# A change to a kernel

A Trainium2 kernel in raw Bass. Each change is traced through the code before it is run; then its result is given, and at the end why.

## The inputs

The reference program's inputs, by name, type and shape:

~~~text
L0_attn_x: float32 [8, 512, 128]
L0_attn_Wq: float32 [128, 128]
L0_attn_bq: float32 [128]
L0_attn_Wk: float32 [128, 128]
L0_attn_bk: float32 [128]
L0_attn_Wv: float32 [128, 128]
L0_attn_bv: float32 [128]
L0_attn_Wo: float32 [128, 128]
L0_attn_bo: float32 [128]
L0_ffn_Wg: float32 [128, 16]
L0_ffn_bg: float32 [16]
L0_ffn_W1: float32 [16, 128, 512]
L0_ffn_b1: float32 [16, 512]
L0_ffn_W2: float32 [16, 512, 128]
L0_ffn_b2: float32 [16, 128]
L1_attn_W_qkv: float32 [384, 128]
L1_ffn_Wq: float32 [128, 128]
L1_ffn_bq: float32 [128]
L1_ffn_Wk: float32 [128, 128]
L1_ffn_bk: float32 [128]
L1_ffn_Wv: float32 [128, 128]
L1_ffn_bv: float32 [128]
L1_ffn_Wo: float32 [128, 128]
L1_ffn_bo: float32 [128]
L1_ffn_router_w: float32 [128, 1]
L1_ffn_router_b: float32 [1]
L1_ffn_W1: float32 [4, 128, 512]
L1_ffn_b1: float32 [4, 512]
L1_ffn_W2: float32 [4, 512, 128]
L1_ffn_b2: float32 [4, 128]
L1_ffn_ln1_g: float32 [128]
L1_ffn_ln1_b: float32 [128]
L1_ffn_ln2_g: float32 [128]
L1_ffn_ln2_b: float32 [128]
~~~

## The kernel

This version passes the check below. Parts that the changes do not touch are left out, as marked.

~~~python
from contextlib import ExitStack
import concourse.bass as bass
from concourse import mybir
ALU = mybir.AluOpType
ACT = mybir.ActivationFunctionType
AX = mybir.AxisListType.X
F32 = mybir.dt.float32
F16 = mybir.dt.float16
I32 = mybir.dt.int32
ds = bass.ds
P = 128
B = 8
S = 512
D = 128
N = B * S
T = S // P
NT = N // P
H = 512
HC = H // P
E0 = 16
CAP = N // E0
E1 = 4
# ... lines 23 to 28 stand in the diff
REGION = N + PAIR
ROWS1 = 3 * REGION + U1 * PAIR
FILLS = 18
NH = 16
DH = D // NH
G = 4
EPS = 1e-5
SCALE_H = float(DH) ** -0.5
WP = H + HC * D + HC + D
WCOL = {}
at = 0
for name, width in (("ident", D), ("q0", D), ("k0", D), ("bq0", 1),
                    ("v0", D), ("o0", D), ("g0", E0), ("q1", D), ("k1", D), ("v1", D), ("qh", D), ("kh", D), ("vh", D),
                    ("oh", D), ("gauss", S), ("bk0", 1), ("bv0", 1), ("bvh", 1)):
    WCOL[name] = (at, at + width)
    at += width
WTOT = at
WFIRST = WCOL["bq0"][1]
RCOL = {}
at = 0
for name, width in (("bo0", D), ("bg0", T * E0), ("rev0", E0), ("boh", D), ("g1", D), ("b1", D),
                    ("g2", D), ("b2", D), ("rw", D), ("bqh", D), ("bkh", D), ("rb", 1), ("iota", P), ("iota256", U1), ("tile", NT), ("place", 1)):
# ... lines 51 to 53 left out
CCOL = {"ident": 0, "tri": D, "ones": 2 * D}
CTOT = 3 * D
VPAD = 16
def build(nc, x_in, w_in, r_in, c_in, pack0_in, pack1_in, out):
    slots0 = nc.dram_tensor("slots0", (N, D), F32).ap()
    y0 = nc.dram_tensor("expert_rows0", (N, D), F32).ap()
    slots1 = nc.dram_tensor("slots1", (ROWS1, RW), F32).ap()
    ctx = ExitStack()
    with ctx:
        def sb(name, shape, dt=F32):
            return ctx.enter_context(nc.sbuf_tensor(name, shape, dt))
# ... lines 65 to 67 left out
        bank = [psum[:, i * 512:(i + 1) * 512] for i in range(8)]
# ... lines 69 to 71 left out
        x_rows = sb("x_rows", [P, NT, RW])
# ... lines 73 to 79 left out
        def W(name):
            return w_all[:, WCOL[name][0]:WCOL[name][1]]
        def R(name):
            return r_all[:, RCOL[name][0]:RCOL[name][1]]
        def C(name):
            return c_all[:, CCOL[name]:CCOL[name] + D]
        def xt(i, of=x_all):
            return x_rows[:, i, of:of + D]
        def x4(i, of=x_all):
            return x_rows[:, i * T:(i + 1) * T, of:of + D]
        def bank3(i, a, b):
            return bank[i][:, 0:a * b].rearrange("p (a b) -> p a b", a=a)
        def bcast(ap, n):
            return ap.unsqueeze(2).broadcast_to([P, ap.shape[1], n])
# ... lines 94 to 101 left out
        xn = sb("xn", [P, T, D])
# ... lines 103 to 120 left out
        held = sb("held", [P, 2 * T, E1])
        oh = sb("oh", [P, NT, E0], F16)
        one = {n: sb("r_" + n, [P, NT]) for n in
               ("lmax", "lsum", "ginv", "gate", "best", "pos", "late", "at", "col", "key", "keyf", "gt",
                "ef")}
        oni = {n: sb("ri_" + n, [P, NT], I32) for n in ("key", "floor", "e")}
        shared = sb("shared", [P, 4 * 4 * S])
        ptm = shared[:, :].rearrange("p (r j n) -> p r j n", r=4, j=4)
        wx = shared[:, 0:NX * WP].rearrange("p (s w) -> p s w", s=NX)
        otm = sb("otm", [P, 2, S])
        toti = sb("toti", [P, E1], I32)
        pairs = sb("pairs", [P, E1])
        starts = sb("starts", [P, E1])
        which = sb("which", [P, 3, U1])
        esum = sb("esum", [P, U1])
        e_of = sb("e_of", [P, U1], I32)
        off_of = sb("off_of", [P, U1], I32)
# ... lines 138 to 144 stand in the diff
        yo = sb("yo", [P, NX, 2, D])
# ... lines 146 to 152 stand in the diff
        ve1 = sb("ve1", [P, 2, 2])
        rs1 = sb("rs1", [P, 2, 2])
        qrows = sb("qrows", [P, 2, G, T, D], F16)
        krows = sb("krows", [P, G, T, D], F16)
        ks = sb("ks", [P, 2, G, T, P], F16)
        qs1 = sb("qs1", [P, 2, G, T, P], F16)
        qs2 = sb("qs2", [P, 2, S], F16)
        vh = sb("vh", [P, 2, VPAD + T * NH * 32])
        rch = sb("rch", [P, T, NH])
        ath = sb("ath", [P, T, D])
        atT = sb("atT", [P, 2, PAIR])
        def by_group(ap, t):
            return ap.rearrange("p (g t c) -> p g t c", g=G, t=T)[:, :, t, :]
        class Signals(dict):
            def __init__(self, phase):
                self.phase = phase
            def __missing__(self, name):
# ... lines 170 to 174 left out
        ready = sem("constants_set")
# ... lines 176 to 188 left out
        GL = Signals("gate0")
        X0 = Signals("exp0")
        X1 = Signals("exp1")
        F = Signals("norm1")
# ... lines 193 to 199 left out
        def normalised(p, s, b, dst, mean, var_e, r):
            nc.gpsimd.tensor_tensor(dst, x4(b), mean.broadcast_to([P, T, D]), ALU.subtract)
            lines["gpsimd"](nc.gpsimd.tensor_tensor(r, var_e, neg_half[:, 0:T], ALU.pow))
            nc.gpsimd.tensor_tensor(dst, dst, bcast(r, D), ALU.mult).then_inc(s["xn"], 1)
        def attn_sp(sp, s, src, behind=lambda: None):
            def body(it, first, last):
                if not first:
                    sp.wait_ge(s["x_loaded"], 16 * it)
                sp.dma_start(x4(it), src[ds(it * S, S), :].rearrange("(t p) d -> p t d", p=P)
# ... lines 209 to 217 left out
        def one_head_pe(pe, s, layer, out_product):
            gated = out_product
            def gate_turn(b):
                pe.wait_ge(GL["xn"], b + 1)
                for t in range(T):
                    ins = nc.tensor.transpose(bank[3][:, t * P:(t + 1) * P], xt(b * T + t, s_all), W("ident"))
                ins.then_inc(GL["xT_ps"], 1)
            def gate_logits(b):
                pe.wait_ge(GL["xT"], b + 1)
                for t in range(T):
                    ins = nc.tensor.matmul(bank[3][:, t * E0:(t + 1) * E0], xgT[:, b % 2, t * P:(t + 1) * P], W("g0"),
                                           start=True, stop=True)
                ins.then_inc(GL["lg_ps"], 1)
            def gate_ranks(b):
# ... lines 232 to 236 left out
                for t in range(T - 1):
                    nc.tensor.matmul(ranks[:, t + 1:, :], C("ones"),
                                     oh[:, b * T + t, :].unsqueeze(1).broadcast_to([P, T - 1 - t, E0]),
                                     start=False, stop=False, skip_group_check=True)
                ins = nc.tensor.matmul(ranks, C("ones"), ohs[:, b, :].unsqueeze(1).broadcast_to([P, T, E0]),
                                       start=False, stop=True)
                ins.then_inc(GL["rank_ps"], 1)
            def transposes(it, first):
                pe.wait_ge(s["xn"], it + 1)
# ... lines 246 to 249 left out
                for t in range(T):
                    ins = nc.tensor.transpose(bank[0][:, t * P:(t + 1) * P], xn[:, t, :], W("ident"))
                ins.then_inc(s["xT_ps"], 1)
            def queries_keys(it, start):
# ... lines 254 to 256 left out
                nc.tensor.matmul(bank[1][:, :], W("q0") if gated else wqk[:, :], xnT[:, :], start=True, stop=True
# ... lines 258 to 262 left out
                nc.tensor.matmul(bank[2][:, :], W("k0"), xnT[:, :], start=True, stop=True).then_inc(s["k_ps"], 1)
            def head_turn():
                pe.wait_ge(M["xn"], 1)
                for t in range(T):
                    ins = nc.tensor.transpose(bank[3][:, t * P:(t + 1) * P], xh[:, t, :], W("ident"))
                ins.then_inc(s["hx_ps"], 1)
            def head_product(name):
                pe.wait_ge(s["hx"], 1)
                for t in range(T):
                    ins = nc.tensor.matmul(by_group(bank[3], t), hx[:, t * P:(t + 1) * P], W(name + "h"),
                                           start=True, stop=True)
                ins.then_inc(s["h" + name + "_ps"], 1)
            def values(it):
# ... lines 276 to 281 left out
                rows_of(xnT, wvo[:, :] if gated else W("v" + layer))
# ... lines 283 to 298 left out
            def turn(it, t, early):
# ... lines 300 to 304 left out
                for c in range(T):
                    ins = nc.tensor.transpose(bank[6 + t % 2][:, c * P:(c + 1) * P],
                                              pr[:, t % 2, c * P:(c + 1) * P], W("ident"))
# ... lines 308 to 353 left out
            if gated:
                pe.wait_ge(consts, 48)
                nc.tensor.matmul(bank[7][:, 0:D], W("bvh").broadcast_to([P, P]), W("oh"), start=True, stop=True)
                nc.tensor.matmul(bank[7][:, D:2 * D], W("q1"), W("k1"), start=True, stop=True).then_inc(C1["fold_ps"], 1)
                nc.tensor.matmul(bank[5][:, 0:D], W("v0"), W("o0"), start=True, stop=True)
                nc.tensor.matmul(bank[5][:, D:2 * D], W("bv0").broadcast_to([P, P]), W("o0"), start=True, stop=True
# ... lines 360 to 373 left out
        def one_head_act(act, s, bq, bv):
            gated = bv is not None
            def gate_turned(b):
                act.wait_ge(GL["xT_ps"], b + 1)
# ... lines 378 to 383 left out
            def x_copy(it, start=False):
                act.wait_ge(s["xT_ps"], it + 1)
# ... lines 386 to 388 left out
            def q_copy(it):
                act.wait_ge(s["q_ps"], it + 1)
                nc.scalar.activation(qT[:, :], bank[1][:, :], ACT.Identity, bias=bq,
                                     scale=1.0 if gated else float(D) ** -0.5).then_inc(s["q"], 1)
# ... lines 393 to 438 left out
        def one_head_dve(v, s, bk, mask):
            gated = mask is not None
            then = lines["vector"]
            def logits(b):
                part = slice(b * T, (b + 1) * T)
                v.wait_ge(GL["lg_ps"], b + 1)
                nc.vector.tensor_tensor(lg[:, b % 2, :, :], bank3(3, T, E0), R("bg0").rearrange("p (t e) -> p t e", t=T),
# ... lines 446 to 450 left out
            def choice(b):
                part = slice(b * T, (b + 1) * T)
                rev = R("rev0").unsqueeze(1).broadcast_to([P, T, E0])
# ... lines 454 to 459 left out
            def place(b):
                part = slice(b * T, (b + 1) * T)
                v.wait_ge(GL["rank_ps"], b + 1)
                nc.vector.tensor_tensor(wide[0][:, b % 2, :, :], ranks, oh[:, part, :], ALU.mult).then_inc(GL["pos"], 1)
                v.wait_ge(GL["pos"], b + 1)
                then(nc.vector.tensor_reduce(one["pos"][:, part], wide[0][:, b % 2, :, :], AX, ALU.add))
                nc.vector.tensor_scalar(one["late"][:, part], one["pos"][:, part], float(CAP), None, ALU.is_ge)
                then(nc.vector.scalar_tensor_tensor(out=one["at"][:, part], in0=one["best"][:, part], scalar=-float(CAP),
                                                    in1=one["pos"][:, part], op0=ALU.mult, op1=ALU.add))
                then(nc.vector.scalar_tensor_tensor(out=one["col"][:, part], in0=one["late"][:, part], scalar=float(PAD),
                                                    in1=one["at"][:, part], op0=ALU.mult, op1=ALU.add))
                nc.vector.tensor_scalar(slot_all[:, part], one["col"][:, part], float(N), None, ALU.add
                                        ).then_inc(GL["slot"], 1)
                then(nc.vector.tensor_reduce(ohsum[:, :], oh[:, part, :].rearrange("p t e -> p e t"), AX, ALU.add))
                nc.vector.tensor_tensor(ohs[:, b + 1, :], ohs[:, b, :], ohsum[:, :], ALU.add).then_inc(GL["ohs"], 1)
                v.wait_ge(GL["ex"], b + 1)
                then(nc.vector.tensor_reduce(one["lsum"][:, part], wide[2][:, b % 2, :, :], AX, ALU.add))
                then(nc.vector.reciprocal(one["ginv"][:, part], one["lsum"][:, part]))
                then(nc.vector.scalar_tensor_tensor(out=one["gate"][:, part], in0=one["late"][:, part], scalar=0.5,
                                                    in1=one["ginv"][:, part], op0=ALU.is_lt, op1=ALU.mult))
# ... lines 480 to 505 left out
            def statistics(it):
# ... lines 507 to 512 left out
                if it >= 2:
                    v.wait_ge(s["xn"], it - 1)
                ln_stats(v, s, it)
            def new_statistics(it):
# ... lines 517 to 523 left out
                if mask is None:
                    v.wait_ge(s["mv2"], it + 1)
                    nc.vector.tensor_copy(mv_all[:, ds(it * T, T), :], mv2[:, :, :]).then_inc(s["mv_all"], 1)
            def body(it, first, more):
# ... lines 528 to 534 left out
                if gated and it >= 3:
                    place(it - 3)
# ... lines 537 to 555 left out
            if not gated:
                v.wait_ge(s["rstd"], 1)
                v.wait_ge(s["stats"], 1)
                for t in range(T):
                    ins = nc.vector.tensor_scalar(xn[:, t, :], xt(t), mv[:, 0, t, 0:1], rstd[:, t:t + 1],
                                                  ALU.subtract, ALU.mult)
                ins.then_inc(s["xn"], 1)
            statistics(1)
            if gated:
# ... lines 565 to 567 left out
                nc.vector.tensor_tensor(R("boh"), bank[7][:, 0:D], R("boh"), ALU.add).then_inc(C1["fold"], 1)
                for k in range(RW - 2 * D):
                    nc.vector.tensor_scalar(x_rows[:, :, 2 * D + k], R("tile"), float(P), R("place"), ALU.mult, ALU.add
                                            ).then_inc(C1["ids"], 1)
                v.wait_ge(A["wvo_ps"], 1)
                nc.vector.tensor_tensor(R("bo0"), bank[5][:, D:2 * D], R("bo0"), ALU.add)
# ... lines 574 to 577 left out
            if gated:
                place(B - 3)
            final(B - 1, 2)
            final(B - 1, 3)
            if gated:
                v.wait_ge(GL["xn"], B - 1)
            new_statistics(B - 1)
            if gated:
# ... lines 586 to 591 left out
                ins.then_inc(GL["xn"], 1)
                logits(B - 2)
                choice(B - 2)
                place(B - 2)
                logits(B - 1)
                choice(B - 1)
                place(B - 1)
        def one_head_pool(p, s, bo, heads_ready=None):
            def norm(it, first):
                p.wait_ge(s["stats"], it + 1)
                if not first:
                    p.wait_ge(s["xT_ps"], it)
                lines["gpsimd"](nc.gpsimd.tensor_tensor(var_eps[:, :], mv[:, it % 2, :, 1], eps[:, 0:T], ALU.add))
                normalised(p, s, it, xn[:, :, :], mv[:, it % 2, :, 0:1], var_eps[:, :], rstd[:, :])
            def gate_rows(b):
                p.wait_ge(s["mv2"], b + 1)
                lines["gpsimd"](nc.gpsimd.tensor_tensor(var2[:, :], mv2[:, :, 1], eps[:, 0:T], ALU.add))
                normalised(p, GL, b, x4(b, s_all), mv2[:, :, 0:1], var2[:, :], rstd2[:, :])
            def dispatch(b):
                p.wait_ge(GL["slot"], b + 1)
                p.wait_ge(GL["fill"], 32)
                for i in range(b * T, (b + 1) * T):
                    nc.gpsimd.indirect_dma_start(
                        out=slots0, out_offset=bass.IndirectOffsetOnAxis(ap=slot_all[:, i:i + 1], axis=0),
                        in_=xt(i, s_all), in_offset=None, bounds_check=N - 1, oob_is_err=False
                    ).then_inc(GL["disp"], 16)
            def collect(b):
                for i in range(b * T, (b + 1) * T):
                    nc.gpsimd.indirect_dma_start(
                        out=xt(i, s_all), out_offset=None, in_=y0,
                        in_offset=bass.IndirectOffsetOnAxis(ap=slot_all[:, i:i + 1], axis=0),
                        bounds_check=N - 1, oob_is_err=False).then_inc(s[f"y{b % 4}"], 16)
# ... lines 624 to 639 left out
            else:
                for it in range(B):
# ... lines 642 to 646 left out
                    nc.gpsimd.tensor_tensor(x4(it), x4(it), bo.unsqueeze(1).broadcast_to([P, T, D]), ALU.add
# ... lines 648 to 658 left out
        def first_sp(sp, s):
            def weights(u):
                sp.dma_start(wx[:, u % NX, :], pack0_in[ds(u, 1), :, :].rearrange("o p w -> (o p) w")
                             ).then_inc(s[f"w{u % NX}"], 16)
            def rows(u):
                sp.dma_start(rg[:, u % NX, :, 0:D], slots0[ds(u * CAP, CAP), :].rearrange("(t p) d -> p t d", p=P)
                             ).then_inc(s[f"g{u % NX}"], 16)
            for u in range(NX):
                weights(u)
            for at in range(0, ROWS1 // P, 2 * NX):
                n = min(2 * NX, ROWS1 // P - at)
                sp.dma_start(slots1.rearrange("(p r) w -> p r w", p=P)[:, at:at + n, :],
                             rg[:, 0:n // 2, :, :].rearrange("p s t w -> p (s t) w")).then_inc(F["fill"], 16)
            sp.wait_ge(F["fill"], 16 * FILLS)
            sp.wait_ge(GL["disp"], 16 * NT)
            for u in range(NX):
                rows(u)
            for u in range(E0):
                sp.wait_ge(s["yo"], u + 1)
                if u + NX < E0:
                    rows(u + NX)
                    weights(u + NX)
                sp.dma_start(y0[ds(u * CAP, CAP), :].rearrange("(t p) d -> p t d", p=P), yo[:, u % NX, :, :]
                             ).then_inc(s[f"st{u % NX}"], 16)
        def first_pe(pe, s):
            def turn(u):
                pe.wait_ge(s[f"g{u % NX}"], 16 * (u // NX + 1))
                for t in range(2):
                    ins = nc.tensor.transpose(bank[4 * (u % 2)][:, t * P:(t + 1) * P], rg[:, u % NX, t, 0:D], W("ident"))
                ins.then_inc(s["xT_ps"], 1)
            def hidden(u):
                pe.wait_ge(s["xT"], u + 1)
                pe.wait_ge(s[f"w{u % NX}"], 16 * (u // NX + 1))
                for c in range(HC):
                    ins = nc.tensor.matmul(bank[4 * (u % 2) + 1 + c // 2][:, (c % 2) * PAIR:(c % 2 + 1) * PAIR],
# ... lines 694 to 696 left out
            def outer(u):
                if u >= 2:
                    pe.wait_ge(s["yo"], u - 1)
# ... lines 700 to 715 left out
        def first_act(act, s):
            def rows_copy(u):
                act.wait_ge(s["xT_ps"], u + 1)
                nc.scalar.copy(exT[:, u % 2, :], bank[4 * (u % 2)][:, 0:PAIR]).then_inc(s["xT"], 1)
            rows_copy(0)
            for u in range(E0):
# ... lines 722 to 724 left out
                for c in range(2):
                    at = H + HC * D + c
                    ins = nc.scalar.activation(hT[:, u % 2, c, :], bank[4 * (u % 2) + 1][:, c * PAIR:(c + 1) * PAIR],
# ... lines 728 to 731 left out
        def first_dve(v, s):
            def relu_half(u):
# ... lines 734 to 736 left out
                for c in range(2, HC):
                    at = H + HC * D + c
                    ins = nc.vector.tensor_scalar(hT[:, u % 2, c, :], bank[4 * (u % 2) + 2][:, (c - 2) * PAIR:(c - 1) * PAIR],
                                                  wx[:, u % NX, at:at + 1], 0.0, ALU.add, ALU.max)
                ins.then_inc(s["hb"], 1)
            def rows(u):
                v.wait_ge(s["y_ps"], u + 1)
                if u >= NX:
                    v.wait_ge(s[f"st{u % NX}"], 16 * (u // NX))
                nc.vector.tensor_tensor(yo[:, u % NX, :, :], bank3(4 * (u % 2) + 3, 2, D),
                                        wx[:, u % NX, WP - D:WP].unsqueeze(1).broadcast_to([P, 2, D]), ALU.add
                                        ).then_inc(s["yo"], 1)
            relu_half(0)
            for u in range(E0):
                if u + 1 < E0:
                    relu_half(u + 1)
                rows(u)
# ... lines 754 to 792 left out
        def round_tiles(r):
            return slice(ROUNDS[r][0] * T, ROUNDS[r][1] * T)
# ... lines 795 to 807 left out
        def heads_pe(pe):
# ... lines 809 to 817 left out
            def score(unit):
# ... lines 819 to 824 left out
                for a in range(2):
                    j = 2 * (p % 2) + a
                    rows = slice(32 * j, 32 * j + 32)
                    ins = nc.tensor.matmul(bank[first + a], qs1[rows, par, g, t, :], ks[rows, par, g, :, :],
                                           start=True, stop=True)
                ins.then_inc(s["s_full"], 1)
            def turned(unit):
# ... lines 832 to 836 left out
                rows = slice(32 * j, 32 * j + 32)
                nc.tensor.matmul(x, ks[rows, n // G % 2, n % G, c, :], qs2[rows, n % 2, :],
                                 start=True, stop=True).then_inc(s["t_full"], 1)
            def mix(m, half):
# ... lines 841 to 847 left out
                part = slice(half * PAIR, (half + 1) * PAIR)
# ... lines 849 to 855 left out
            def do(unit):
# ... lines 857 to 865 left out
                if kind == "xT":
                    pe.wait_ge(s["xn"], b + 1)
                    for t in range(T):
                        ins = nc.tensor.transpose(x[:, t * P:(t + 1) * P], xh[:, t, :], W("ident"))
                elif kind in ("Q", "K"):
                    pe.wait_ge(s["t_free"], T_NO["xT", b, 0] + 1)
                    for t in range(T):
                        ins = nc.tensor.matmul(by_group(x, t), xnT[:, t * P:(t + 1) * P],
                                               W("qh" if kind == "Q" else "kh"), start=True, stop=True)
                elif kind == "V":
                    turned_rows = xnT[:, :] if b else hx
                    for t in range(T):
                        ins = nc.tensor.matmul(x[:, t * D:(t + 1) * D], turned_rows[:, t * P:(t + 1) * P], W("vh"),
                                               start=True, stop=True)
                elif kind == "RK":
                    tiles = round_tiles(b)
                    n = tiles.stop - tiles.start
                    part = x[:, 0:n * E1].rearrange("p (t e) -> p t e", t=n)
                    pe.wait_ge(F["oh"], b + 1)
                    pe.wait_ge(F["ohs"], b + 1)
                    nc.tensor.matmul(part, C("tri"), oh[:, tiles, 0:E1], start=True, stop=False)
                    for t in range(n - 1):
                        nc.tensor.matmul(part[:, t + 1:, :], C("ones"),
                                         oh[:, tiles.start + t, 0:E1].unsqueeze(1).broadcast_to([P, n - 1 - t, E1]),
                                         start=False, stop=False, skip_group_check=True)
                    ins = nc.tensor.matmul(part, C("ones"), ohs[:, b, 0:E1].unsqueeze(1).broadcast_to([P, n, E1]),
# ... lines 892 to 898 left out
                elif kind == "BT":
                    pe.wait_ge(s["otm"], 2 * b + 2)
                    for a in range(2):
                        for half in range(2):
                            at, t = 2 * a + half, 2 * k + a
                            ins = nc.tensor.transpose(x[:, at * P:(at + 1) * P], otm[:, half, t * P:(t + 1) * P],
                                                      W("ident"))
                elif kind == "AT":
                    pe.wait_ge(s["s_free"], S_NO["BT", b, k] + 1)
                    for a in range(2):
                        ins = nc.tensor.transpose(x[:, a * P:(a + 1) * P], ath[:, 2 * k + a, :], W("ident"))
                elif kind == "WO":
                    pe.wait_ge(s["t_free"], T_NO["AT", b, k] + 1)
                    for a in range(2):
                        ins = nc.tensor.matmul(x[:, a * P:(a + 1) * P], atT[:, k, a * P:(a + 1) * P], W("oh"),
# ... lines 914 to 921 left out
        def heads_act(act):
            s = M
            def do(unit):
# ... lines 925 to 949 left out
                elif kind == "AT":
                    ins = nc.scalar.copy(atT[:, k, :], x[:, 0:PAIR])
# ... lines 952 to 957 left out
            def key_sums(b):
                act.wait_ge(F["dot"], b + 1)
# ... lines 960 to 962 left out
                ins.then_inc(F["key"], 1)
# ... lines 964 to 970 left out
        def heads_dve(v):
# ... lines 972 to 977 left out
            def do(unit):
# ... lines 979 to 986 left out
                elif kind == "BT":
# ... lines 988 to 990 left out
                    nc.vector.tensor_tensor(ath[:, 2 * k:2 * k + 2, :].rearrange("p t (h e) -> p t h e", h=NH),
                                            x4d[:, :, :, 0:DH], inv.unsqueeze(3).broadcast_to([P, 2, NH, DH]), ALU.mult
                                            ).then_inc(s["s_free"], 1)
                elif kind == "WO":
                    part = slice(2 * k, 2 * k + 2)
                    nc.vector.tensor_tensor(x4(b, s_all)[:, part, :], x[:, 0:PAIR].rearrange("p (t d) -> p t d", t=2),
                                            x4(b, s_all)[:, part, :], ALU.add).then_inc(s["s_free"], 1)
# ... lines 998 to 1000 left out
                    if k == 1:
                        lines["vector"](ins)
                        if b > 0:
                            v.wait_ge(F["xc"], b)
                        for t in range(T):
                            ins = nc.vector.bn_aggr(mv2[:, t, :], stats2[:, t, :])
                        ins.then_inc(F["mv"], 1)
                elif kind == "RK":
                    place(b, x)
            then = lines["vector"]
            def choose(r):
                part = round_tiles(r)
                n = part.stop - part.start
                key, keyf, gt, ef = (one[name][:, part] for name in ("key", "keyf", "gt", "ef"))
                then(nc.vector.tensor_scalar(oni["key"][:, part], key, R("rb"), None, ALU.add))
                then(nc.vector.tensor_copy(keyf, oni["key"][:, part]))
                then(nc.vector.scalar_tensor_tensor(out=gt, in0=key, scalar=R("rb"), in1=keyf, op0=ALU.add, op1=ALU.is_lt))
# ... lines 1018 to 1020 left out
                nc.vector.tensor_tensor(oh[:, part, 0:E1], R("iota")[:, 0:E1].unsqueeze(1).broadcast_to([P, n, E1]),
                                        bcast(ef, E1), ALU.is_equal).then_inc(F["oh"], 1)
            def place(r, x):
                part = round_tiles(r)
                n = part.stop - part.start
                ranks1 = x[:, 0:n * E1].rearrange("p (t e) -> p t e", t=n)
                v.wait_ge(F["oh"], r + 1)
                nc.vector.tensor_tensor(held[:, 0:n, :], ranks1, oh[:, part, 0:E1], ALU.mult).then_inc(s["s_free"], 1)
                v.wait_ge(s["s_free"], S_NO["RK", r, 0] + 1)
                then(nc.vector.tensor_reduce(one["pos"][:, part], held[:, 0:n, :], AX, ALU.add))
                nc.vector.scalar_tensor_tensor(out=slot_all[:, part], in0=one["ef"][:, part], scalar=float(REGION),
                                               in1=one["pos"][:, part], op0=ALU.mult, op1=ALU.add).then_inc(F["slot"], 1)
                then(nc.vector.tensor_reduce(ohsum[:, 0:E1], oh[:, part, 0:E1].rearrange("p t e -> p e t"), AX, ALU.add))
                nc.vector.tensor_tensor(ohs[:, r + 1, 0:E1], ohs[:, r, 0:E1], ohsum[:, 0:E1], ALU.add
                                        ).then_inc(F["ohs"], 1)
            def last_rows():
                b = B - 1
                v.wait_ge(F["mv"], B)
                for t in range(T):
                    ins = nc.vector.scalar_tensor_tensor(out=xt(b * T + t, s_all), in0=xt(b * T + t, s_all),
                                                         scalar=mv2[:, t, 0:1], in1=R("g1"),
                                                         op0=ALU.subtract, op1=ALU.mult)
                then(ins)
                v.wait_ge(F["rstd"], B)
                for t in range(T):
                    ins = nc.vector.scalar_tensor_tensor(out=xt(b * T + t, s_all), in0=xt(b * T + t, s_all),
                                                         scalar=rstd2[:, t:t + 1], in1=R("b1"),
                                                         op0=ALU.mult, op1=ALU.add)
                ins.then_inc(F["x1"], 1)
                v.wait_ge(F["x1"], B)
                v.wait_ge(F["key"], B - 1)
                then(nc.vector.tensor_tensor(dots, x4(b, s_all), R("rw").unsqueeze(1).broadcast_to([P, T, D]), ALU.mult))
                then(nc.vector.tensor_reduce(one["key"][:, b * T:], dots, AX, ALU.add))
            def units_of_rows(x):
                total = x[:, P:P + E1]
                then(nc.vector.tensor_scalar(toti[:, :], total, float(PAIR - 1), None, ALU.add))
                then(nc.vector.tensor_scalar(toti[:, :], toti[:, :], 8, None, ALU.logical_shift_right))
                then(nc.vector.tensor_copy(pairs[:, :], toti[:, :]))
                nc.vector.tensor_scalar(coef[:, :], pairs[:, :], -float(PAIR), float(REGION), ALU.mult, ALU.add)
# ... lines 1060 to 1062 left out
                for e in range(1, E1):
                    ins = nc.vector.tensor_scalar(which[:, e - 1, :], R("iota")[:, 0:U1], starts[:, e:e + 1], None, ALU.is_ge)
                then(ins)
                then(nc.vector.tensor_tensor(esum[:, :], which[:, 0, :], which[:, 1, :], ALU.add))
                nc.vector.tensor_tensor(e_of[:, :], esum[:, :], which[:, 2, :], ALU.add).then_inc(F["e_of"], 1)
                at = R("iota256")
# ... lines 1069 to 1075 left out
                ins.then_inc(F["off"], 1)
            nc.vector.memset(ohs[:, 0, :], 0.0).then_inc(F["ohs"], 1)
            for u in range(-LEAD, END):
                for unit in units(u):
                    do(unit)
                if u < STEPS and u % 32 == 29 and u // 32 in ROUND_OF:
                    v.wait_ge(F["key"], u // 32)
# ... lines 1083 to 1087 left out
        def heads_norm_pool(p):
# ... lines 1089 to 1093 left out
            def normalised(b):
# ... lines 1095 to 1100 left out
                lines["gpsimd"](nc.gpsimd.tensor_tensor(xh, x4(b), mv_all[:, ds(b * T, T), 0:1].broadcast_to([P, T, D]),
                                                        ALU.subtract))
                nc.gpsimd.tensor_tensor(xh, xh, bcast(rstd_all[:, ds(b * T, T)], D), ALU.mult
                                        ).then_inc(s["xn"], 1)
                p.wait_ge(s["xn"], b + 1)
                nc.gpsimd.tensor_tensor(x4(b, s_all), xh, R("boh").unsqueeze(1).broadcast_to([P, T, D]), ALU.add
                                        ).then_inc(s["sres"], 1)
            return deviations, normalised
        def heads_pool(p):
            s = M
            deviations, normalised = heads_norm_pool(p)
            def split(b):
                for name, src in (("q", qT[:, :] if b else hq), ("k", kT[:, :] if b else hk)):
# ... lines 1114 to 1121 left out
                    rows = (qrows[:, b % 2, :, :, :] if name == "q" else krows[:, :, :, :]).rearrange(
# ... lines 1123 to 1126 left out
                    bias = R(f"b{name}h").rearrange("p (g c) -> p g c", g=G).unsqueeze(2).broadcast_to([P, G, T, D // G])
                    lines["gpsimd"](nc.gpsimd.tensor_tensor(src4, src4, bias, ALU.add))
                    src8 = src.rearrange("p (a d) -> p a d", d=DH)
                    if name == "q":
                        nc.gpsimd.memset(rows[:, :, 3 * DH:3 * DH + 1], 0.0)
                    both = rows[:, :, 0:2 * step].rearrange("p a (h d) -> p a h d", h=2)[:, :, :, 0:DH]
                    lines["gpsimd"](nc.gpsimd.tensor_copy(both, src8.unsqueeze(2).broadcast_to([P, T * NH, 2, DH])))
                    nc.gpsimd.tensor_tensor(rows[:, :, at:at + DH], src8, rows[:, :, 0:DH], ALU.subtract
                                            ).then_inc(s[name + "_split"], 1)
            def deviation1(b):
                p.wait_ge(F["mv"], b + 1)
                lines["gpsimd"](nc.gpsimd.tensor_tensor(var2[:, :], mv2[:, :, 1], eps[:, 0:T], ALU.add))
                nc.gpsimd.tensor_tensor(rstd2[:, :], var2[:, :], neg_half[:, 0:T], ALU.pow).then_inc(F["rstd"], 1)
            def norm1(b):
                xw = x4(b, s_all)
                deviation1(b)
                nc.gpsimd.tensor_tensor(xw, xw, mv2[:, :, 0:1].broadcast_to([P, T, D]), ALU.subtract).then_inc(F["xc"], 1)
                p.wait_ge(F["rstd"], b + 1)
                p.wait_ge(F["xc"], b + 1)
                lines["gpsimd"](nc.gpsimd.tensor_tensor(xw, xw, bcast(rstd2[:, :], D), ALU.mult))
                lines["gpsimd"](nc.gpsimd.tensor_tensor(xw, xw, R("g1").unsqueeze(1).broadcast_to([P, T, D]), ALU.mult))
                nc.gpsimd.tensor_tensor(xw, xw, R("b1").unsqueeze(1).broadcast_to([P, T, D]), ALU.add
                                        ).then_inc(F["x1"], 1)
                p.wait_ge(F["x1"], b + 1)
                if b > 0:
# ... lines 1152 to 1159 stand in the diff
                    nc.gpsimd.indirect_dma_start(
                        out=slots1, out_offset=bass.IndirectOffsetOnAxis(ap=slot_all[:, i:i + 1], axis=0),
                        in_=x_rows[:, i, :], in_offset=None, bounds_check=ROWS1 - 1, oob_is_err=False
                    ).then_inc(F["disp"], 16)
            split(0)
            normalised(1)
            deviations(slice(2 * T, NT), B)
            for b in range(B):
                if b + 1 < B:
# ... lines 1169 to 1179 stand in the diff
        def heads_sp(sp):
            s = M
            def turn_pieces(b):
                sp.wait_ge(s["q_split"], b + 1)
                sp.dma_start_transpose(qs1[:, b % 2, :, :, :].rearrange("p g t n -> p (g t) n"),
                                       qrows[:, b % 2, :, :, :].rearrange("p g t c -> p (g t c)")).then_inc(s["q_in"], 16)
                sp.wait_ge(s["k_split"], b + 1)
                sp.dma_start_transpose(ks[:, b % 2, :, :, :].rearrange("p g t n -> p (g t) n"),
                                       krows[:, :, :, :].rearrange("p g t c -> p (g t c)")).then_inc(s["k_in"], 16)
            def turn_maxima(n):
                sp.wait_ge(s["s_free"], S_NO["S", n, 7] + 1)
                sp.dma_start_transpose(qs2[:, n % 2, :].rearrange("p (t n) -> p t n", t=T),
                                       qrows[:, n // G % 2, n % G, :, :].rearrange("p t c -> p (t c)")).then_inc(s["q2_in"], 16)
            sp.wait_ge(s["ones"], 1)
            turn_pieces(0)
            for n in range(B * G):
                turn_maxima(n)
                if n % G == 2 and n // G + 1 < B:
                    turn_pieces(n // G + 1)
        def second_sp(sp, s):
            def expert(u):
                return sp.value_load(e_of[0:1, u:u + 1], min_val=0, max_val=E1 - 1)
            def place(u):
                return sp.value_load(off_of[0:1, u:u + 1], min_val=0, max_val=ROWS1 - PAIR)
            def weights(u, e):
# ... lines 1205 to 1212 stand in the diff
            at = place(0)
            sp.wait_ge(F["disp"], 16 * NT)
            rows(0, at)
# ... lines 1216 to 1236 stand in the diff
                pe.wait_ge(s[f"w{u % NX}"], 16 * (u // NX + 1))
                for c in range(HC):
                    w = wx[:, u % NX, c * P:(c + 1) * P]
                    ins = nc.tensor.matmul(bank[4 * (u % 2) + 1 + c // 2][:, (c % 2) * PAIR:(c % 2 + 1) * PAIR],
                                           w, exT[:, u % 2, :], start=True, stop=True)
                    if c % 2:
                        ins.then_inc(s["hb_ps" if c > 1 else "ha_ps"], 1)
            def outer(u):
                if u >= 2:
                    pe.wait_ge(s["yr"], u - 1)
                for t in range(2):
                    for c in range(HC):
                        if t == 0 and c % 2 == 0:
                            pe.wait_ge(s["hb" if c else "ha"], u + 1)
                        w = wx[:, u % NX, H + c * D:H + (c + 1) * D]
                        ins = nc.tensor.matmul(bank[4 * (u % 2) + 3][:, t * D:(t + 1) * D],
                                               hT[:, u % 2, c, t * P:(t + 1) * P], w,
# ... lines 1254 to 1256 left out
            for u in range(U1 + 1):
                if u < U1:
                    hidden(u)
                if u + 1 < U1:
# ... lines 1261 to 1263 left out
        def second_act(act, s):
            def rows_copy(u):
                act.wait_ge(s["xT_ps"], u + 1)
                nc.scalar.copy(exT[:, u % 2, :], bank[4 * (u % 2)][:, 0:PAIR]).then_inc(s["xT"], 1)
            def relu(u):
# ... lines 1269 to 1271 left out
                for c in range(HC):
                    if c % 2 == 0:
                        act.wait_ge(s["hb_ps" if c else "ha_ps"], u + 1)
                    ins = nc.scalar.activation(hT[:, u % 2, c, :],
                                               bank[4 * (u % 2) + 1 + c // 2][:, (c % 2) * PAIR:(c % 2 + 1) * PAIR],
                                               ACT.Relu, bias=wx[:, u % NX, H + HC * D + c:H + HC * D + c + 1])
                    if c % 2:
                        ins.then_inc(s["hb" if c > 1 else "ha"], 1)
            def normal(u):
                act.wait_ge(s["nmr"], u + 1)
                if u >= 2:
                    act.wait_ge(s["yo"], u - 1)
                for t in range(2):
                    ins = nc.scalar.activation(yn[:, u % 2, t, :], yr[:, u % 2, t, :], ACT.Identity,
                                               bias=nmr[:, u % 2, t:t + 1], scale=rs1[:, u % 2, t:t + 1])
                ins.then_inc(s["yn"], 1)
            rows_copy(0)
            for u in range(U1 + 2):
                if u < U1:
                    relu(u)
                if u + 1 < U1:
                    rows_copy(u + 1)
                if u >= 2:
# ... lines 1295 to 1305 stand in the diff
                v.wait_ge(s["y_ps"], u + 1)
                if u >= 2:
                    v.wait_ge(s["yo"], u - 1)
                v.wait_ge(s["pre"], u + 1)
                nc.vector.tensor_tensor(yr[:, u % 2, :, :], bank3(4 * (u % 2) + 3, 2, D), pre[:, u % 2, :, :],
                                        ALU.add).then_inc(s["yr"], 1)
                v.wait_ge(s["yr"], u + 1)
                for t in range(2):
                    ins = nc.vector.bn_stats(st1[:, t, :], yr[:, u % 2, t, :])
                lines["vector"](ins)
                for t in range(2):
                    ins = nc.vector.bn_aggr(mv1[:, u % 2, t, :], st1[:, t, :])
                lines["vector"](ins)
                nc.vector.tensor_scalar(ve1[:, u % 2, :], mv1[:, u % 2, :, 1], EPS, None, ALU.add
                                        ).then_inc(s["var"], 1)
            def shift(u):
                v.wait_ge(s["rs"], u + 1)
                nc.vector.scalar_tensor_tensor(out=nmr[:, u % 2, :], in0=mv1[:, u % 2, :, 0], scalar=-1.0,
                                               in1=rs1[:, u % 2, :], op0=ALU.mult, op1=ALU.mult).then_inc(s["nmr"], 1)
            def final(u):
                v.wait_ge(s["yn"], u + 1)
                lines["vector"](nc.vector.tensor_tensor(yn[:, u % 2, :, :], yn[:, u % 2, :, :],
# ... lines 1328 to 1334 stand in the diff
                if u + 1 < U1:
# ... lines 1336 to 1350 stand in the diff
                    p.wait_ge(s["yn"], u - 1)
                nc.gpsimd.tensor_tensor(rs1[:, u % 2, :], ve1[:, u % 2, :], neg_half[:, 0:2], ALU.pow
                                        ).then_inc(s["rs"], 1)
            def deliver(u):
                p.wait_ge(s["ids"], u + 1)
                p.wait_ge(s["yo"], u + 1)
                for t in range(2):
                    nc.gpsimd.indirect_dma_start(
                        out=out, out_offset=bass.IndirectOffsetOnAxis(ap=ids[:, u % NI, t:t + 1], axis=0),
                        in_=yo[:, u % NX, t, :], in_offset=None,
                        bounds_check=N - 1, oob_is_err=False).then_inc(s[f"s{u % NX}"], 16)
            numbers(0)
            for u in range(U1 + 2):
                if u + 1 < U1:
                    numbers(u + 1)
                if u < U1:
                    deviation(u)
                if u >= 2:
                    deliver(u - 2)
        block = ctx.enter_context(nc.Block())
        @block.sync
        def _(sp):
            def constants():
                sp.dma_start(r_all[:, :], r_in).then_inc(consts, 16)
                sp.dma_start(c_all[:, :], c_in).then_inc(consts, 16)
            attn_sp(sp, A, x_in, constants)
# ... lines 1377 to 1383 stand in the diff
        @block.scalar
        def _(act):
            act.dma_start(w_all[:, 0:WFIRST], w_in[:, 0:WFIRST]).then_inc(first_weights, 16)
            act.dma_start(w_all[:, WFIRST:], w_in[:, WFIRST:]).then_inc(consts, 16)
            act.wait_ge(first_weights, 16)
            nc.scalar.copy(rinv[:, 0:1], W("bq0"))
            one_head_act(act, A, W("bq0"), W("bv0"))
            first_act(act, X0)
            one_head_act(act, C1, 0.0, None)
            heads_act(act)
            second_act(act, X1)
# ... lines 1395 to 1402 stand in the diff
            heads_dve(v)
            second_dve(v, X1)
        @block.gpsimd
        def _(p):
            lines["gpsimd"] = Line(p, sem("gpsimd_done"))
            nc.gpsimd.memset(neg_half[:, :], -0.5).then_inc(ready, 1)
            nc.gpsimd.memset(eps[:, :], EPS).then_inc(ready, 1)
            vh_heads = vh[:, :, VPAD:].rearrange("p b (h e) -> p b h e", e=32)
            nc.gpsimd.memset(vh[:, :, 0:VPAD], 0.0).then_inc(ready, 1)
            nc.gpsimd.memset(vh_heads[:, :, :, DH + 1:], 0.0).then_inc(ready, 1)
            nc.gpsimd.memset(vh_heads[:, :, :, DH:DH + 1], 1.0).then_inc(ready, 1)
            p.wait_ge(ready, READY)
            one_head_pool(p, A, R("bo0"))
            nc.gpsimd.memset(qrows[:, :, :, :, :], 0.0)
            lines["gpsimd"](nc.gpsimd.memset(krows[:, :, :, :], 0.0))
            nc.gpsimd.memset(krows[:, :, :, 3 * DH::32], 1.0).then_inc(M["ones"], 1)
            deviations, normalised = heads_norm_pool(p)
# ... lines 1420 to 1433 left out
def lay_out(x):
# ... lines 1435 to 1452 left out
    put("ident", np.eye(P, dtype=f))
    place = np.arange(S, dtype=f)
    put("gauss", np.exp(f(-0.5) * ((place - f(S / 2)) / f(S / 4)) ** 2) * f(float(D) ** -0.5))
# ... lines 1456 to 1469 left out
    row("b2", x["L1_ffn_ln2_b"])
# ... lines 1471 to 1475 left out
    row("iota256", PAIR * np.arange(U1, dtype=f))
    row("tile", np.arange(NT, dtype=f))
    row("place", np.arange(P, dtype=f)[:, None])
# ... lines 1479 to 1482 left out
    def pack(e, w1, b1, w2, b2):
# ... lines 1484 to 1487 left out
        out[:, :, WP - D:] = b2[:, None, :]
        return out
    return {
        "x": np.ascontiguousarray(x["L0_attn_x"]).reshape(N, D),
        "weights": w, "rows": r, "constants": c,
# ... lines 1493 to 1495 left out
def program(nc, arrays):
    args = [nc.dram_tensor(name, a.shape, mybir.dt.from_np(a.dtype), kind="ExternalInput").ap()
            for name, a in arrays.items()]
    out = nc.dram_tensor("out", (N, D), F32, kind="ExternalOutput").ap()
# ... lines 1500 to 1509 left out
~~~

## The check

Each version is built for the chip and then run in the instruction-level simulator with its race detector on. The run must end, and the outputs must be finite and agree with the reference within bounds. A version can fail by a data race, a semaphore race, a deadlock, NaN or inf, wrong values, a read of memory that it has not written, or a refusal by the build. The simulator fills memory that was never written with NaN and refuses most reads of bytes that still belong to an earlier tile. The race detector takes semaphore waits and drains, with what follows from them, as order. Queue order serves between TensorE's matmuls and transposes, except in the row-tile case below; on another engine it does not order a compute instruction's write after an earlier compute instruction's read, whatever the distance. It also counts as data races, when nothing orders them, two engines on one PSUM bank and 32-partition quadrant, reads included; two matmuls from different row tiles of one tiling mode into one bank and quadrant; and two Pool instructions in which different Q7 cores both read or both write the same 16 partitions, the cores being counted from each operand's start partition. A wait on an engine's compute instruction covers its earlier compute instructions. Most reads of SBUF or PSUM bytes last written under another tensor's name are refused, padding included.

## Change 1, to the kernel above

~~~diff
--- before.py
+++ after.py
@@ -23,6 +23,7 @@
 PAIR = 2 * P
 U1 = 19
 NX = 4
+NR = 6
 NI = 2 * NX
 PAD = 8192
 RW = 2 * D + 4
@@ -138,7 +139,7 @@
         at_of = sb("at_of", [P, 2, U1])
         coef = sb("coef", [P, E1])
         ids = sb("ids", [P, NI, 2], I32)
-        rg = sb("rg", [P, NX, 2, RW])
+        rg = sb("rg", [P, NR, 2, RW])
         exT = sb("exT", [P, 2, PAIR])
         hT = pr_mem[:, :].rearrange("p (s c n) -> p s c n", s=2, c=HC)
         yb = sb("yb", [P, 2, 2, D])
@@ -146,7 +147,6 @@
         yr = sb("yr", [P, 2, 2, D])
         yn = sb("yn", [P, 2, 2, D])
         pre = sb("pre", [P, 2, 2, D])
-        bx = sb("bx", [P, 4, 2, D])
         nmr = sb("nmr", [P, 2, 2])
         st1 = sb("st1", [P, 2, 6])
         mv1 = sb("mv1", [P, 2, 2, 2])
@@ -1152,8 +1152,13 @@
                     p.wait_ge(F["key"], b)
                 nc.gpsimd.tensor_tensor(dots, xw, R("rw").unsqueeze(1).broadcast_to([P, T, D]), ALU.mult
                                         ).then_inc(F["dot"], 1)
+            def residual(b):
+                p.wait_ge(s["xn"], b + 1)
+                nc.gpsimd.tensor_tensor(x4(b), x4(b), R("b2").unsqueeze(1).broadcast_to([P, T, D]), ALU.add
+                                        ).then_inc(F["res"], 1)
             def dispatch(r):
                 p.wait_ge(F["slot"], r + 1)
+                p.wait_ge(F["res"], round_tiles(r).stop // T)
                 if r == 0:
                     p.wait_ge(F["fill"], 16 * FILLS)
                 for i in range(NT)[round_tiles(r)]:
@@ -1169,11 +1174,13 @@
                     split(b + 1)
                 if b > 0:
                     norm1(b - 1)
+                    residual(b - 1)
                 if b + 2 < B:
                     normalised(b + 2)
                 if b in (3, 5, 7):
                     dispatch((b - 3) // 2)
             dispatch(len(ROUNDS) - 2)
+            residual(B - 1)
             deviation1(B - 1)
             p.wait_ge(F["x1"], B)
             dispatch(len(ROUNDS) - 1)
@@ -1205,8 +1212,8 @@
                 sp.dma_start(wx[:, u % NX, :], pack1_in[ds(e, 1), :, :].rearrange("o p w -> (o p) w")
                              ).then_inc(s[f"w{u % NX}"], 16)
             def rows(u, at):
-                sp.dma_start(rg[:, u % NX, :, :], slots1[ds(at, PAIR), :].rearrange("(t p) w -> p t w", p=P)
-                             ).then_inc(s[f"g{u % NX}"], 16)
+                sp.dma_start(rg[:, u % NR, :, :], slots1[ds(at, PAIR), :].rearrange("(t p) w -> p t w", p=P)
+                             ).then_inc(s[f"g{u % NR}"], 16)
             sp.wait_ge(F["e_of"], 1)
             weights(0, expert(0))
             sp.wait_ge(F["off"], 1)
@@ -1216,21 +1223,25 @@
             for u in range(1, NX):
                 weights(u, expert(u))
                 rows(u, place(u))
+            for u in range(NX, NR):
+                rows(u, place(u))
             for u in range(NX, U1):
-                e, at = expert(u), place(u)
-                sp.wait_ge(s["pre"], u - NX + 1)
-                sp.wait_ge(s["ids"], u - NX + 1)
-                sp.wait_ge(s["xT_ps"], u - NX + 1)
-                rows(u, at)
+                e = expert(u)
                 sp.wait_ge(s["y_ps"], u - NX + 1)
                 weights(u, e)
+                r = u + NR - NX
+                if r < U1:
+                    at = place(r)
+                    sp.wait_ge(s["yo"], r - NR + 1)
+                    sp.wait_ge(s["ids"], r - NR + 1)
+                    rows(r, at)
             for slot in range(NX):
                 sp.wait_ge(s[f"s{slot}"], 32 * ((U1 - slot + NX - 1) // NX))
         def second_pe(pe, s):
             def turn(u):
-                pe.wait_ge(s[f"g{u % NX}"], 16 * (u // NX + 1))
+                pe.wait_ge(s[f"g{u % NR}"], 16 * (u // NR + 1))
                 for t in range(2):
-                    ins = nc.tensor.transpose(bank[4 * (u % 2)][:, t * P:(t + 1) * P], rg[:, u % NX, t, 0:D], W("ident"))
+                    ins = nc.tensor.transpose(bank[4 * (u % 2)][:, t * P:(t + 1) * P], rg[:, u % NR, t, 0:D], W("ident"))
                 ins.then_inc(s["xT_ps"], 1)
             def hidden(u):
                 pe.wait_ge(s["xT"], u + 1)
@@ -1295,11 +1306,9 @@
                     normal(u - 2)
         def second_dve(v, s):
             def ahead(u):
-                v.wait_ge(s[f"g{u % NX}"], 16 * (u // NX + 1))
+                v.wait_ge(s[f"g{u % NR}"], 16 * (u // NR + 1))
                 v.wait_ge(s[f"w{u % NX}"], 16 * (u // NX + 1))
-                nc.vector.tensor_tensor(bx[:, u % 4, :, :], rg[:, u % NX, :, D:2 * D],
-                                        R("b2").unsqueeze(1).broadcast_to([P, 2, D]), ALU.add)
-                nc.vector.tensor_tensor(pre[:, u % 2, :, :], rg[:, u % NX, :, 0:D],
+                nc.vector.tensor_tensor(pre[:, u % 2, :, :], rg[:, u % NR, :, 0:D],
                                         wx[:, u % NX, WP - D:WP].unsqueeze(1).broadcast_to([P, 2, D]), ALU.add
                                         ).then_inc(s["pre"], 1)
             def statistics(u):
@@ -1328,7 +1337,7 @@
                                                         R("g2").unsqueeze(1).broadcast_to([P, 2, D]), ALU.mult))
                 if u >= NX:
                     v.wait_ge(s[f"s{u % NX}"], 32 * (u // NX))
-                nc.vector.tensor_tensor(yo[:, u % NX, :, :], yn[:, u % 2, :, :], bx[:, u % 4, :, :], ALU.add
+                nc.vector.tensor_tensor(yo[:, u % NX, :, :], yn[:, u % 2, :, :], rg[:, u % NR, :, D:2 * D], ALU.add
                                         ).then_inc(s["yo"], 1)
             ahead(0)
             for u in range(U1 + 2):
@@ -1336,15 +1345,16 @@
                     ahead(u + 1)
                 if u >= 2:
                     final(u - 2)
+                if 1 <= u <= U1:
+                    shift(u - 1)
                 if u < U1:
                     statistics(u)
-                    shift(u)
         def second_pool(p, s):
             def numbers(u):
-                p.wait_ge(s[f"g{u % NX}"], 16 * (u // NX + 1))
+                p.wait_ge(s[f"g{u % NR}"], 16 * (u // NR + 1))
                 if u >= NI:
                     p.wait_ge(s[f"s{u % NX}"], 32 * ((u - NI) // NX + 1))
-                nc.gpsimd.tensor_copy(ids[:, u % NI, :], rg[:, u % NX, :, 2 * D]).then_inc(s["ids"], 1)
+                nc.gpsimd.tensor_copy(ids[:, u % NI, :], rg[:, u % NR, :, 2 * D]).then_inc(s["ids"], 1)
             def deviation(u):
                 p.wait_ge(s["var"], u + 1)
                 if u >= 2:
@@ -1377,7 +1387,7 @@
             sp.wait_ge(ready, READY)
             for half in range(2):
                 sp.dma_start(slots0[ds(half * (N // 2), N // 2), :].rearrange("(p r) d -> p (r d)", p=P),
-                             rg[:, :, :, :].rearrange("p s t w -> p (s t w)")[:, 0:N * D // (2 * P)]).then_inc(GL["fill"], 16)
+                             rg[:, 0:NX, :, :].rearrange("p s t w -> p (s t w)")[:, 0:N * D // (2 * P)]).then_inc(GL["fill"], 16)
             first_sp(sp, X0)
             heads_sp(sp)
             second_sp(sp, X1)
@@ -1395,8 +1405,8 @@
         @block.vector
         def _(v):
             lines["vector"] = Line(v, sem("vector_done"))
-            nc.vector.memset(rg[:, :, :, 0:2 * D], 0.0).then_inc(ready, 1)
-            nc.vector.memset(rg[:, :, :, 2 * D:], float(PAD)).then_inc(ready, 1)
+            nc.vector.memset(rg[:, 0:NX, :, 0:2 * D], 0.0).then_inc(ready, 1)
+            nc.vector.memset(rg[:, 0:NX, :, 2 * D:], float(PAD)).then_inc(ready, 1)
             one_head_dve(v, A, W("bk0"), W("gauss"))
             first_dve(v, X0)
             one_head_dve(v, C1, None, None)
~~~

### Trace

1. The hunks, in order.
- `NR = 6` is a new constant.
- `rg` grows from 4 to 6 slots and `bx` goes.
- `residual(b)` on Pool adds `b2` into `x4(b)` in place and increments `F["res"]`; `dispatch(r)` waits on it.
- Pool calls `residual(b - 1)` after `norm1(b - 1)`, and `residual(B - 1)` after the loop.
- `second_sp.rows` uses slot and semaphore `u % NR`. The refill loop drops its waits on `pre` and `xT_ps`, keeps `y_ps` before `weights(u)`, and puts `yo` and `ids` before `rows(u + 2)`.
- PE, Vector and Pool read `rg[:, u % NR]`. `final` adds the `rg` columns D:2D instead of `bx`.
- `shift(u - 1)` moves ahead of `statistics(u)`.
- The fill and the memsets are narrowed to `0:NX`.

2. Space and shapes. `rg` gains 2·2·260·4 = 4160 bytes per partition, and `bx` frees 4·2·128·4 = 4096. Net growth is 64 bytes, which is small; no total can be formed. `rg[:, 0:NX]` is contiguous per partition, 2080 words. The slots0 fill takes N·D/(2P) = 2048 of them, so the slice fits.

3. Are slots 4 and 5 read before they are written? `first_sp` uses slots `u % NX` and `rg[:, 0:n // 2]` with n at most 8, so at most slot 3. Slots 4 and 5 are first written by `rows(4)` and `rows(5)` at full width RW, and their readers wait on `g4` and `g5` at 16. Slot 0 is written by rows 0, 6, 12 and 18, and the wait values 16·(u//6+1) give 16, 32, 48, 64. Counts match.

4. `residual`. Could it overwrite `x4(b)` while `normalised(b)` still reads it? The subtract that reads `x4(b)` is followed by a `lines["gpsimd"]` wait, and the multiply increments `s["xn"]`. `p.wait_ge(s["xn"], b + 1)` puts both before the add. Both operands are SBUF, fp32, over all partitions, so Pool may execute it. At b = 3 the residuals 0, 1, 2 are issued, so `F["res"]` reaches 3. The contents of `ROUNDS` are left out, but round 0 there already needs rows whose `norm1` has been issued, also blocks 0..2. After the loop res reaches 7, then 8 for the last round. The wait in `dispatch` also orders the adds before the DMA reads. No printed line blocks here.

5. Reuse of `rg`. `rows(r)` overwrites the slot of unit r−6 after `yo >= r-5` and `ids >= r-5`. `final(r-6)` is the last Vector reader and Pool's `numbers(r-6)` is covered by `ids`. For PE's transposes: `final` follows `yn`, `yn` follows `nmr`, and that follows `statistics`, which waits on `y_ps`, a later PE instruction. All readers are covered.

6. The moved `shift`. Vector trip u runs ahead(u+1), final(u−2), shift(u−1), statistics(u). Trip 0: ahead(1), statistics(0). Trip 1: ahead(2), shift(0), statistics(1). Trip 19: final(17), shift(18). Trip 20: final(18). Every unit 0..18 has one shift. Does statistics(u+1) overwrite `mv1` slot (u−1)%2 while shift(u−1) reads it? final(u−1) precedes it in trip u+1 and waits `yn >= u`; ACT's normal(u−1) waits `nmr >= u`, which is shift(u−1). `ve1` is covered by shift's wait on `rs`. For `rs1`, deviation(u) waits `yn >= u-1`, which follows shift(u−2).

7. Deadlock. SP trip u waits `y_ps >= u-3`, `yo >= u-3`, `ids >= u-3`. Trip 4: y_ps 1, then yo 1. final(0) runs in Vector trip 2 after ahead(3), which needs w3 and g3, both preloaded. ACT's normal(0) follows relu(2), which needs w2. Trip 10: yo 7, from final(6) in Vector trip 8 after ahead(9); w9 and g9 were issued in SP trips 9 and 7. Trip 16 is the last with rows (r = 18); trips 17 and 18 only load weights. No cycle appears in the printed waits.

8. The removed waits on `pre` and `xT_ps`. `weights(u)` writes all of `wx[:, u % NX, :]`. Readers of the old unit u−4 are PE's hidden and outer, ACT's relu bias, and Vector's `ahead(u-4)`, which reads `wx[:, u % NX, WP - D:WP]`. `y_ps >= u-3` covers PE, and ACT through `ha` and `hb`. What covers Vector's `ahead(u-4)`? Formerly `sp.wait_ge(s["pre"], u - NX + 1)` came before the weights.

9. Middle trip, u = 10: SP trip 9 already waited `yo >= 6`, final(5), in Vector trip 7 after ahead(8). ahead(6) is thus complete, since a wait covers earlier instructions of that engine. Trip 5: SP trip 4 waited `yo >= 1`, whose final(0) comes after ahead(3), so ahead(1) is covered.

10. First trip, u = 4: nothing earlier in this loop. SP has waited only for `e_of`, `off` and `disp`, all before Vector's `ahead(0)`. Then `y_ps >= 1`. Does that follow ahead(0)? PE's outer(0) has no `yr` wait, since `if u >= 2`. It needs `ha`/`hb` from ACT's relu(0), which needs `ha_ps`/`hb_ps`. hidden(0) needs `xT` and `w0`; rows_copy(0) needs `xT_ps`; turn(0) needs `g0`. hidden(1) and turn(1), if they precede outer(0), need xT, w1 and g1. The Vector stage supplies none of these. The hidden start of relu (1269 to 1271) and PE lines 1254 to 1256 and 1261 to 1263 are left out; nothing printed ties them to `pre` 0.

11. Therefore the DMA `weights(4)` into `wx` slot 0 and the Vector read of the same columns in `ahead(0)` have no order. In time the read probably comes much earlier, so values would stay right, but between a Vector read and an SP DMA the detector takes only waits and drains, with what follows from them, as order. The wait on `s["pre"]` inside `statistics(0)` is on Vector itself and does not reach SP before this DMA.

12. Weighing. The rg rotation, the residual add and the moved shift all close. The remaining fault is the unordered overwrite of `wx` slot 0 at the first refill, present on every schedule because it is a missing edge. The forecast is a reported data race; the only reservation is the left-out lines.

Verdict before the run: it fails with a data race (chance of passing: 12 in 100).

### Result

The version failed with a data race.

~~~text
RaceCondition: Single-core race (core 0)
WRITE(shared) without proper synchronization with prior op READ(shared) which is DVE instruction #1130, but this WRITE is only synchronized with DVE instructions through #1129. The current op is SDMA packets on HWDGE queue of SP (qSPDynamicHW) engines 0,1,2,3,4,5,6,7,8,9,10,11,12,13,14,15 (#136 on engine 0).
Prior Instruction I-5119 : DVE TensorTensor wait:S[exp1_w0]>=16 out=[dt.float32@pre_set:[[512, 128], [1, 256]]] in=[dt.float32@rg_set:[[3120, 128], [260, 2], [1, 128]], dt.float32@shared_set+1028:[[8192, 128], [0, 2], [1, 128]]] op=AluOpType.add  update:S[exp1_pre]++1
Current Instruction I-410 :  SP DMACopy out=[dt.float32@shared_set:[[8192, 128], [1, 1156]], R64[SP_bcreg0_lo:SP_bcreg0_hi]] in=[dt.float32@experts1_set:R[SP_tmp_408][[1156, 128], [1, 1156]], R64[SP_bcreg0_lo:SP_bcreg0_hi]] queue=qSPDynamicHW mode=Copy oob_is_err=True cce_op=AluOpType.bypass single_packet=False ant_dge_precooked=True  update:S[exp1_w0]+=16
~~~

## Trying a fix

Step 11 found this fault. Current Instruction I-410 is `weights(4, e)`, the refill of `wx` slot 0; prior I-5119, DVE instruction #1130, is `ahead(0)`, which reads that slot at word 1028 and increments `exp1_pre`. SP needs the `pre` wait back before `weights(u, e)`.

~~~diff
--- before.py
+++ after.py
@@ -1228,4 +1228,5 @@
             for u in range(NX, U1):
                 e = expert(u)
+                sp.wait_ge(s["pre"], u - NX + 1)
                 sp.wait_ge(s["y_ps"], u - NX + 1)
                 weights(u, e)
~~~

At u = 4 the wait asks `pre` for 1, which only `ahead(0)` supplies, so its read precedes the refill; later trips follow the same count. `ahead(u-4)` needs only older loads, and at most unit 14 is asked for, so no cycle arises. No memory or semaphore is added. The `rg` reuse and moved `shift` close by steps 5 and 6. A second fault behind this one, most likely around `residual` and left-out readers of `x4(b)`, remains the main risk. Chance of passing: 88 in 100.

The patched version passed the check.

The pass confirms that the restored `pre` wait closes the reported race and that no second fault stood behind it in the simulator; the patched version was not run on a chip. It is a cure: it puts back the one removed `pre` wait, now directly before the `y_ps` wait, and keeps the rest of the change. From u = 5 on the wait adds no order, since earlier `yo` waits already cover those reads. The one thing given up is that `weights(4)` may no longer start before `ahead(0)` is done.

## Why change 1 failed

The check decides the case: only semaphore waits and drains, with what follows from them, order an SP DMA after a Vector read. Before the change, `sp.wait_ge(s["pre"], u - NX + 1)` stood ahead of `rows(u, at)` and so ahead of `weights(u, e)` too.

On a chip nothing would enforce the order either: the Trainium skill ("Trainium Architecture — The Big Picture") calls unsynchronised access to the same memory a real hazard. The read is likely finished long before the whole PE and ACT chain, so actual damage is unclear (not run).

The trace in hindsight. The forecast before the first run was right, and by the true cause. Steps 8, 10 and 11 decided it and hold. Step 9 rightly limits the gap to u = 4; trips 17 and 18, which wait for no `yo` of their own, are covered by `yo >= 13` in trip 16, since `final(12)` comes after `ahead(15)`.

Step 10 rested on left-out PE lines and the left-out start of `relu`; the message shows that they give no edge. The pass of the patched version supports steps 3 to 7 on `rg`, `residual`, the moved `shift` and deadlock, in the simulator. Step 4's account of the rounds still rests on the left-out `ROUNDS`.

To carry over. When a refill loop's waits are regrouped because one buffer gets deeper rotation, list every reader of each buffer the loop still overwrites and check the first refill on its own. Here later trips were covered by a preceding `yo` wait, but the first refill of `wx` was not.
